# A change to a kernel

A Trainium2 kernel in raw Bass for eight cores. Each change is traced through the code before it is run; then its result is given, and at the end why.

## The inputs

From the reference program:

~~~python
kernel_name = 'mk_seq_preln_d1_jaxref_1024_d74f6b'
def setup_inputs(seed: int = 0):
    np.random.seed(seed)
    _w = jnp.asarray
    def _L0_attn_setup():
        import math
        import jax, jax.numpy as jnp
        import numpy as np
        HEADS = 16
        REL_WINDOW = 128
        key = jax.random.key(seed)
        k1, k2, k3, k4, k5 = jax.random.split(key, 5)
        b, s, d = (2, 2048, 1024)
        hd = d // HEADS
        R = 2 * REL_WINDOW + 1
        return {'x': jax.random.normal(k1, (b, s, d), dtype=jnp.float32), 'Wqkv': jax.random.normal(k2, (3 * d, d), dtype=jnp.float32) * (1.0 / math.sqrt(d)), 'bqkv': jax.random.normal(k3, (3 * d,), dtype=jnp.float32) * 0.02, 'Wr': jax.random.normal(k4, (R, hd), dtype=jnp.float32) * (1.0 / math.sqrt(hd)), 'br': jax.random.normal(k5, (R,), dtype=jnp.float32) * 0.02}
    _L0_attn_in = _L0_attn_setup()
    def _L0_ffn_setup():
        import jax, jax.numpy as jnp
        import numpy as np
        H_DIM, E_DIM = (1024, 512)
        N_SHARED, N_ROUTED, TOP_K = (2, 16, 4)
        B, S = (4, 2048)
        key = jax.random.key(seed)
        ks = jax.random.split(key, 6)
        sc = 1.0 / np.sqrt(H_DIM)
        ec = 1.0 / np.sqrt(E_DIM)
        return {'x': jax.random.normal(ks[0], (B, S, H_DIM), dtype=jnp.float32), 'shared_up': jax.random.uniform(ks[1], (N_SHARED, E_DIM, H_DIM), jnp.float32, -sc, sc), 'shared_down': jax.random.uniform(ks[2], (N_SHARED, H_DIM, E_DIM), jnp.float32, -ec, ec), 'routed_up': jax.random.uniform(ks[3], (N_ROUTED, E_DIM, H_DIM), jnp.float32, -sc, sc), 'routed_down': jax.random.uniform(ks[4], (N_ROUTED, H_DIM, E_DIM), jnp.float32, -ec, ec), 'router_w': jax.random.uniform(ks[5], (N_ROUTED, H_DIM), jnp.float32, -sc, sc)}
    _L0_ffn_in = _L0_ffn_setup()
    _d = {
        "L0_attn_x": _L0_attn_in["x"],
        "L0_attn_Wqkv": _L0_attn_in["Wqkv"],
        "L0_attn_bqkv": _L0_attn_in["bqkv"],
        "L0_attn_Wr": _L0_attn_in["Wr"],
        "L0_attn_br": _L0_attn_in["br"],
        "L0_ffn_shared_up": _L0_ffn_in["shared_up"],
        "L0_ffn_shared_down": _L0_ffn_in["shared_down"],
        "L0_ffn_routed_up": _L0_ffn_in["routed_up"],
        "L0_ffn_routed_down": _L0_ffn_in["routed_down"],
        "L0_ffn_router_w": _L0_ffn_in["router_w"],
    }
    _x0 = _d["L0_attn_x"]
    _d["L0_attn_x"] = jax.random.normal(jax.random.fold_in(jax.random.key(seed), 1), (4, 4096, 1024), dtype=_x0.dtype)
    del _x0
    return _d
~~~

## The kernel

This version passes the check below. Parts that the changes do not touch are left out, as marked.

~~~python
import contextlib
import numpy as np
import ml_dtypes
import concourse.bass as bass
import concourse.mybir as mybir
from concourse.bass_utils import run_bass_kernel_spmd
F32 = mybir.dt.float32
BF16 = mybir.dt.bfloat16
I32 = mybir.dt.int32
U32 = mybir.dt.uint32
AF = mybir.ActivationFunctionType
ALU = mybir.AluOpType
AX = mybir.AxisListType
BF = ml_dtypes.bfloat16
D, S, NQ = 1024, 4096, 2048
NE, ED = 16, 512
EPS = 1e-5
MSLACK = 24.0
ROW = 1060
NTILE = 47
SLOTS = NTILE * 256
SKIP = 1 << 20
GROUPS = [("k", 0), ("k", 1), ("q", 0), ("q", 1), ("k", 2), ("q", 2), ("k", 3), ("q", 3),
          ("k", 4), ("k", 5), ("k", 6), ("k", 7)]
NJ = 8 * len(GROUPS)
def projection_events():
    per_group = [4, 2, 2, 2, 2, 2, 2, 2, 4, 4, 2, 0]
    ev, t = [("T", i) for i in range(4)], 4
# ... lines 29 to 53 left out
ORDER = [chunk_order(b) for b in range(4)]
def band_parts(b, kc):
    out = []
    for qt in range(4 * b, 4 * b + 4):
# ... lines 58 to 67 left out
def build_program():
    nc = bass.Bass("TRN2", target_bir_lowering=False)
    es = contextlib.ExitStack()
    din = lambda n, s, dt=F32: nc.dram_tensor(n, s, dt, kind="ExternalInput")
    x_i = din("x", [S, D])
    wq_i, wk_i, wv_i = din("wq", [128, 8192]), din("wk", [128, 8192]), din("wv", [128, 8192])
    bq_i, bk_i, bv_i = din("bq", [128, 8]), din("bk", [128, 8]), din("bv", [1, D])
    wr_i, br_i = din("wr", [64, 512]), din("br", [1, 512])
# ... lines 76 to 80 left out
    indk_i = din("indk", [34, S], BF16)
# ... lines 82 to 85 left out
    pcol_i = din("pcol", [128, 1])
    tid_i = din("tid", [128, 16], I32)
    slot_i = din("slot0", [256, ROW // 2], I32)
    wall_i = din("wall", [18 * 128, 8192])
# ... lines 90 to 96 stand in the diff
    xd_hbm = nc.dram_tensor("xd_hbm", [SLOTS, ROW // 2], I32)
    wbf_hbm = nc.dram_tensor("wbf_hbm", [NE * 128, 8192], BF16)
    sbt = lambda n, s, dt: es.enter_context(nc.sbuf_tensor(n, s, dt))
    r1 = sbt("r1", [128, 32768], BF16)
# ... lines 101 to 114 stand in the diff
    io48 = sbt("io48_sb", [128, 48], F32)
    io8 = sbt("io8_sb", [128, 8], F32)
    pcol = sbt("pcol_sb", [128, 1], F32)
    tid = sbt("tid_sb", [128, 16], I32)
    wedge = sbt("wedge", [128, 256], BF16)
    selq = sbt("selq_sb", [128, 128], BF16)
    bq = sbt("bq_sb", [128, 8], F32)
    bk8 = sbt("bk8_sb", [128, 8], F32)
    bea = sbt("bea_sb", [32, 1], F32)
    beb = sbt("beb_sb", [32, 1], F32)
    epsc = sbt("epsc", [128, 1], F32)
    bst = sbt("bst", [128, 24], F32)
    mv = sbt("mv", [128, 6], F32)
    sd = sbt("sd", [128, 3], F32)
    kmx = sbt("kmx", [16, 8], F32)
    nsc = sbt("nsc", [32, 16], F32)
    mv2 = sbt("mv2", [128, 32], F32)
    rs2 = sbt("rs2", [128, 16], F32)
    rcp = sbt("rcp", [128, 8], F32)
# ... lines 134 to 139 left out
    BANK = [S0[:, 0:512], S0[:, 512:1024], S1[:, 0:512], S1[:, 512:1024]]
    MA, MB = MISC[:, 0:512], MISC[:, 512:1024]
    MH = [MA, MB]
    def f32v(t, off, n):
        return t[:, off:off + 2 * n].bitcast(F32)
    xn_t = r1
    wk_s, wq_s, wv_s = r2[:, 0:8192], r2[:, 8192:16384], r3
    xin = [f32v(r7, 2048 * i, 1024) for i in range(3)]
    xnb = [r7[:, 6144 + 1024 * i:7168 + 1024 * i] for i in range(2)]
    kst = [r8[:, 512 * i:512 * i + 512] for i in range(4)]
    sq = [r8[:, 2048 + 512 * i:2560 + 512 * i] for i in range(2)]
    vst = [r8[:, 3072 + 1040 * i:4112 + 1040 * i] for i in range(2)]
    bvb = f32v(r8, 5152, 1024)
    wrf = r4[:, 20480:21504].bitcast(F32)
# ... lines 154 to 157 left out
    nq = f32v(r4, 12288, 2048)
    hi = r4[:, 16384:18432]
    lo = r4[:, 18432:20480]
    kp = [[r2[:, p * 8192 + h * 4096:p * 8192 + (h + 1) * 4096] for h in range(2)] for p in range(2)]
# ... lines 162 to 168 stand in the diff
    xrs = r7[:, 9216:10240]
    h_t = [f32v(r1, 2048 * t, 1024) for t in range(16)]
    xt = [r3[:, c * 2048:(c + 1) * 2048] for c in range(4)] + [r8[:, c * 2048:(c + 1) * 2048] for c in range(4)]
    wsh = [r2[:, 0:8192], r2[:, 8192:16384]]
# ... lines 173 to 175 left out
    rf = lambda off, n: f32v(r7, 2 * off, n)
    pr_ = rf(0, 256)
    gt_ = rf(256, 256)
    mk_ = r7[:, 1024:1280]
    mx_ = rf(640, 128)
    ix_ = r7[:, 1536:1792].bitcast(U32)
# ... lines 182 to 186 left out
    pos = r7[:, 2 * 3328:2 * 3392].bitcast(I32)
    te_ = rf(3392, 128)
    oh48 = rf(3600, 768)
    idw = r7[:, 2 * 4368:2 * 4416].bitcast(I32)
    idf = rf(4416, 48)
    ef_ = rf(4480, 48)
    wb = [r1[:, 0:8192], r1[:, 8192:16384], r2[:, 0:8192], r2[:, 8192:16384]]
    yb = [[f32v(r1, 16384 + 4096 * i + 2048 * h, 1024) for h in range(2)] for i in range(2)]
    xd = [r4[:, 2 * ROW * i:2 * ROW * (i + 1)] for i in range(3)]
# ... lines 196 to 207 stand in the diff
    kdone = lambda gi: sum(1 for k, _ in GROUPS[:gi] if k == "k")
    qdone = lambda gi: sum(1 for k, _ in GROUPS[:gi] if k == "q")
    RPSTEP = [2, 4, 6, 8, 12, 14, 16, 18]
    EPSTEP = [5, 9]
# ... lines 212 to 215 left out
    rp0 = [s["r0s"], s["r0t"]]
    def wait_pair(E, ch):
        if ch == 0:
            E.wait_ge(s["k0l"], 16 * 8)
        else:
            E.wait_ge(kql[ch % 2], 16 * (8 + 6 * (ch // 2) if ch % 2 else 6 * (ch // 2)))
    def wait_band(E, B):
        if B == 0:
            E.wait_ge(s["b0l"], 32)
        else:
            E.wait_ge(bl[B % 2], 32 * ((B + 1) // 2))
    def wait_rp_store(E, B, g):
        if B == 0:
            E.wait_ge(rp0[g], 16)
        else:
# ... lines 231 to 240 stand in the diff
            E.dma_start(out=dst, in_=src).then_inc(s["cst"], 16)
# ... lines 242 to 261 stand in the diff
                E.wait_ge(s["qkm"], 32 * (B - 1))
# ... lines 263 to 286 stand in the diff
                    band_load(B + 1, g)
            if B >= 29:
                for u in range(4):
                    t = 4 * (B - 29) + u
                    E.wait_ge(s["lxn"], t + 1)
                    E.dma_start(out=xr_hbm.ap()[t * 128:(t + 1) * 128, 0:512], in_=xrs.bitcast(I32)).then_inc(s["xrd"], 16)
        for t in range(12, 16):
            E.wait_ge(s["lxn"], t + 1)
            E.dma_start(out=xr_hbm.ap()[t * 128:(t + 1) * 128, 0:512], in_=xrs.bitcast(I32)).then_inc(s["xrd"], 16)
        E.wait_ge(s["mkv"], 2)
        E.dma_start(out=bass.AP(xr_hbm, 512, [[ROW // 2, 128], [64 * ROW, 16], [1, 18]]),
                    in_=r4[:, 21684:22260].bitcast(I32).rearrange("p (a b) -> p a b", a=16)).then_inc(s["tls"], 16)
        E.wait_ge(s["tls"], 16)
        E.wait_ge(s["xrd"], 16 * 16)
        def out_store(t):
            E.wait_ge(s["dvd"], 2 * t + 2)
            E.dma_start(out=out_d.ap()[t * 128:(t + 1) * 128, :], in_=h_t[t]).then_inc(s["sto"], 16)
# ... lines 304 to 313 left out
        for j in range(NTILE):
            if j >= 3:
                E.wait_ge(s["tm2"], 2 * (j - 2))
                E.wait_ge(s["ggv"], j - 2)
# ... lines 318 to 320 left out
            E.dma_start(out=xd[j % 3].bitcast(I32).rearrange("p (a b) -> p a b", a=2),
                        in_=bass.AP(xd_hbm, b0 * ROW // 2, [[ROW // 2, 128], [64 * ROW, 2], [1, ROW // 2]])).then_inc(xdl[j % 3], 16)
        E.wait_ge(s["sto"], 16 * 16)
        E.wait_ge(s["odz"], 16 * 2)
# ... lines 325 to 354 stand in the diff
        for h in range(2):
            E.dma_start(out=qp[0][h][0:64, :], in_=q_hbm.ap()[0, h * 64:(h + 1) * 64, :]).then_inc(s["k0l"], 16)
            E.dma_start(out=kp[0][h][0:64, :], in_=k_hbm.ap()[0, h * 64:(h + 1) * 64, :]).then_inc(s["k0l"], 16)
            E.dma_start(out=kp[0][h][64:98, :], in_=indk_i.ap()).then_inc(s["k0l"], 16)
        E.wait_ge(s["zax"], 32)
        E.wait_ge(s["auxd"], 2)
        for row, src in ((0, hi), (1, lo)):
            E.dma_start(out=bass.AP(aux_hbm, row * NQ, [[34 * NQ, 16], [1, NQ]]), in_=src[0:16, :]).then_inc(s["axs"], 16)
            E.dma_start(out=bass.AP(aux_hbm, (2 + 16 * row) * NQ, [[34 * NQ, 16], [NQ + 128, 16], [1, 128]]),
                        in_=src[16:32, :].rearrange("p (a b) -> p a b", a=16)).then_inc(s["axs"], 16)
        E.wait_ge(s["axs"], 64)
        for h in range(2):
            E.dma_start(out=qp[0][h][64:98, :], in_=aux_hbm.ap()[h]).then_inc(s["k0l"], 16)
        def v_part(q):
# ... lines 369 to 408 stand in the diff
                        in_=wall_i.ap()[128:256, q * 4096:(q + 1) * 4096]).then_inc(s["w1l"], 16)
        E.wait_ge(s["xdi"], 16 * NTILE)
        E.wait_ge(s["wcs"], 16 * 64)
        E.wait_ge(s["psv"], 1)
        for t in range(16):
            E.wait_ge(rgl[t % 5], 16 * (t // 5 + 1))
            for k in range(4):
                E.indirect_dma_start(out=xd_hbm.ap()[:, :],
                                     out_offset=bass.IndirectOffsetOnAxis(ap=pos[:, 4 * t + k:4 * t + k + 1], axis=0),
                                     in_=ring[t % 5].bitcast(I32), in_offset=None).then_inc(sc[t % 5], 16)
        last_row = E.to_reg(NE * 128 - 1)
        def weights(j):
            l = j % 4
            if j >= 4:
                E.wait_ge(s["dm2"], 2 * (j - 3))
            elif l < 2:
# ... lines 425 to 433 left out
        for j in range(NTILE):
# ... lines 435 to 438 left out
            for half in range(2):
                E.wait_ge(s["yv" if half == 0 else "ya"], j + 1)
                E.indirect_dma_start(out=out_d.ap()[:, :],
                                     out_offset=bass.IndirectOffsetOnAxis(
                                         ap=gid[:, (j % 4) * 2 + half:(j % 4) * 2 + half + 1], axis=0),
                                     in_=yb[j % 2][half], in_offset=None, compute_op=ALU.add).then_inc(sa[j % 2], 16)
    def tensor_program(E):
        def mm(dst, lhsT, rhs, start, stop):
            return E.matmul(dst, lhsT, rhs, start=start, stop=stop, skip_group_check=True)
        E.wait_ge(s["wrm"], 1)
        mm(MB[0:32, :], ones[0:64, 0:32], wrsq[0:64, :], True, True).then_inc(s["wrr"], 1)
        E.wait_ge(s["cst"], 16 * 14)
        for kind, j in events:
            if kind == "T":
                E.wait_ge(s["xnv"], j + 1)
# ... lines 454 to 459 left out
                    op = E.transpose(dst[:, c * 128:(c + 1) * 128], xnb[j % 2][:, c * 128:(c + 1) * 128], iden[:, :])
                op.then_inc(s["tpd"], 1)
            elif kind == "S":
# ... lines 463 to 474 stand in the diff
                gi, fc = divmod(j, 8)
                E.wait_ge(s["sqv"], j + 1)
                if fc == 0:
                    E.wait_ge(s["nrk"], kdone(gi))
                    E.wait_ge(s["nrq"], qdone(gi))
                op = mm(PVt[0:16, 0:512], selq[:, fc * 16:(fc + 1) * 16], sq[j % 2], fc == 0, fc == 7)
                if GROUPS[gi][0] == "q":
                    op = mm(PVt[0:32, 512:1024], wedge[:, fc * 32:(fc + 1) * 32], kst[j % 4], fc == 0, fc == 7)
                op.then_inc(s["nmm"], 1)
        def rp_mm(B, u):
# ... lines 485 to 492 stand in the diff
            for half in range(2):
                for dc in range(8):
                    op = mm(SC[c % 2][:, half * 512:(half + 1) * 512], xn_t[:, dc * 4096 + c * 128:dc * 4096 + (c + 1) * 128],
                            wv_s[:, dc * 1024 + half * 512:dc * 1024 + (half + 1) * 512], dc == 0, dc == 7)
            op.then_inc(s["vmm"], 1)
# ... lines 498 to 502 left out
        E.wait_ge(s["vev"], 32)
        E.wait_ge(s["nrk"], 8)
        E.wait_ge(s["nrq"], 4)
        def epi_mm(B, h):
            E.wait_ge(s["pvc"], B + 1)
            if 2 * B + h:
                E.wait_ge(s["epm"], 2 * B + h)
            if B >= 29:
                E.wait_ge(s["xtv"], 4 * (B - 28))
# ... lines 512 to 514 left out
            op.then_inc(s["otm"], 1)
        def ln_mm(t):
            E.wait_ge(s["lxn"], t + 1)
            E.wait_ge(s["epm"], 2 * (28 + t // 4) + 2)
            if t:
                E.wait_ge(s["xtv"], t)
            dst = MB.bitcast(BF16)
            for c in range(8):
                op = E.transpose(dst[:, c * 128:(c + 1) * 128], xrs[:, c * 128:(c + 1) * 128], iden[:, :])
            op.then_inc(s["ltm"], 1)
        def pv(m):
# ... lines 526 to 537 stand in the diff
            for h in range(2):
                op = mm(PVt[0:65, h * 512:(h + 1) * 512], vp[p][:, kc * 130 + h * 65:kc * 130 + (h + 1) * 65],
                        pt[m % 4][:, h * 512:(h + 1) * 512], i == 0, i == 31)
            op.then_inc(s["pvm"], 1)
        for B in range(32):
            ch, b = divmod(B, 4)
            p = ch % 2
            if b == 0:
                wait_pair(E, ch)
            for i in range(32):
                n, kc = 32 * B + i, ORDER[b][i]
                if n >= 2:
                    E.wait_ge(s["ex"], n - 1)
                parts = band_parts(b, kc)
                for h in range(2):
                    op = mm(SC[n % 2][:, h * 512:(h + 1) * 512], kp[p][h][0:98, kc * 128:(kc + 1) * 128],
                            qp[p][h][0:98, b * 512:(b + 1) * 512], True, not parts)
                if parts:
                    wait_band(E, B)
                    if b in (0, 3):
                        E.wait_ge(s["bov"], 2 * ch + (1 if b == 0 else 2))
# ... lines 559 to 564 left out
                op.then_inc(s["qkm"], 1)
# ... lines 566 to 569 left out
                if i in RPSTEP and B + 1 < 32:
                    if i == RPSTEP[0] and b == 3:
                        wait_pair(E, ch + 1)
# ... lines 573 to 578 left out
        E.wait_ge(s["w0l"], 32)
        E.wait_ge(s["ex"], 1024)
        nu = 0
        def up(b, e):
            E.wait_ge(s["xtv"], 4 * b + 4)
# ... lines 584 to 600 left out
        E.wait_ge(s["xtv"], 16)
        E.wait_ge(s["zax"], 32)
        for t in range(16):
            for c in range(8):
                op = mm(MA[:, t * 16:(t + 1) * 16], xt[c][:, t * 128:(t + 1) * 128], wrt[:, c * 16:(c + 1) * 16],
                        c == 0, c == 7)
        op.then_inc(s["lgm"], 1)
        for b, e in UORD[3:5]:
            up(b, e)
        E.wait_ge(s["mkv"], 1)
        E.wait_ge(s["lgr"], 1)
# ... lines 612 to 618 stand in the diff
        op.then_inc(s["rkm"], 1)
        for b, e in UORD[5:]:
            up(b, e)
        for b in range(4):
            E.wait_ge(s["gl"], udone(b))
            for q in range(4):
                for half in range(2):
                    d = (b * 4 + q) * 2 + half
                    if d >= 2:
                        E.wait_ge(s["dvd"], d - 1)
                    else:
                        E.wait_ge(s["pvc"], 32)
                    for e in range(2):
                        for ec in range(4):
                            op = mm(PVt[:, half * 512:(half + 1) * 512],
                                    act[b][:, (e * 4 + ec) * 512 + q * 128:(e * 4 + ec) * 512 + (q + 1) * 128],
                                    wsh[e][:, 4096 + ec * 1024 + half * 512:4096 + ec * 1024 + (half + 1) * 512],
                                    e == 0 and ec == 0, e == 1 and ec == 3)
                    op.then_inc(s["dm"], 1)
        def turn(j):
            E.wait_ge(xdl[j % 3], 16 * (j // 3 + 1))
            for half in range(2):
                if j:
                    E.wait_ge(s["xdv" if half == 0 else "xda"], j)
                else:
                    E.wait_ge(s["psv"], 1)
                    E.wait_ge(s["epm"], 64)
                    E.wait_ge(s["xtv"], 16)
# ... lines 647 to 650 left out
                op.then_inc(s["tm2"], 1)
        def up2(j):
            E.wait_ge(s["xdv"], j + 1)
            E.wait_ge(s["xda"], j + 1)
            E.wait_ge(wl[j % 4], 16 * (j // 4 + 1))
            for g in range(2):
                if j:
                    E.wait_ge(s["gl2"], 2 * (j - 1) + g + 1)
# ... lines 659 to 664 left out
                op.then_inc(s["um2"], 1)
        def down2(j):
            E.wait_ge(s["gl2"], 2 * j + 2)
            for half in range(2):
                if j:
                    E.wait_ge(s["yv" if half == 0 else "ya"], j)
# ... lines 671 to 673 left out
                for hh in range(2):
                    for ec in range(4):
                        op = mm(dst[:, hh * 512:(hh + 1) * 512], ac2[j % 2][:, ec * 256 + half * 128:ec * 256 + half * 128 + 128],
                                wb[j % 4][:, 4096 + ec * 1024 + hh * 512:4096 + ec * 1024 + (hh + 1) * 512],
                                ec == 0, ec == 3)
                op.then_inc(s["dm2"], 1)
# ... lines 680 to 682 left out
        for j in range(NTILE):
            if j + 1 < NTILE:
                up2(j + 1)
            if j + 2 < NTILE:
                turn(j + 2)
            down2(j)
    def vector_program(E):
        E.memset(ones[:, :], 1.0)
        E.memset(epsc[:, :], EPS)
        for i in range(2):
            E.memset(bass.AP(r8, 3072 + 1040 * i + 64, [[8192, 128], [65, 16], [1, 1]]), 1.0)
# ... lines 694 to 706 stand in the diff
        E.wait_ge(s["wrr"], 1)
        E.reduce_max(nsc[0:32, 0:1], MB[0:32, :], axis=AX.X)
        E.drain().then_inc(s["ini"], 1)
        def stats(t):
            E.wait_ge(xl[t % 3], 16 * (t // 3 + 1))
            if t >= 3:
                E.wait_ge(s["sdd"], t - 2)
            E.bn_stats(bst[:, 0:6], xin[t % 3][:, 0:512])
            E.bn_stats(bst[:, 6:12], xin[t % 3][:, 512:1024])
# ... lines 716 to 718 left out
        def norm(t):
# ... lines 720 to 726 left out
            E.drain().then_inc(s["xnv"], 1)
# ... lines 728 to 732 left out
        for kind, j in events:
            if kind == "T":
# ... lines 735 to 738 left out
            elif kind == "S":
                E.wait_ge(s["kev"], j + 1)
                if j >= 2:
                    E.wait_ge(s["nmm"], j - 1)
                E.tensor_mul(sq[j % 2], kst[j % 4], kst[j % 4]).then_inc(s["sqv"], 1)
            elif j % 8 == 7 and GROUPS[j // 8][0] == "k":
                sl = GROUPS[j // 8][1]
                E.wait_ge(s["nmm"], j + 1)
# ... lines 747 to 757 stand in the diff
                E.wait_ge(vs[c % 2], 16 * (c // 2))
            E.tensor_add(vst[c % 2].rearrange("p (a b) -> p a b", a=16)[:, :, 0:64],
                         SC[c % 2][:, :].rearrange("p (a b) -> p a b", a=16),
                         bvb.rearrange("p (a b) -> p a b", a=16)).then_inc(s["vev"], 1)
# ... lines 762 to 765 left out
            elif c == 1:
# ... lines 767 to 777 left out
            elif c == 2:
                E.tensor_copy(hi[0:32, :], eg[0:32, :])
                E.drain().then_inc(s["auxd"], 1)
            elif c == 3:
# ... lines 782 to 788 stand in the diff
            wait_band(E, B)
            qt, th, col = (0, 0, 0) if B % 4 == 0 else (3, 2, 1)
            for h in range(2):
                o = ((qt * 2) + h) * 384 + th * 128
                op = E.tensor_scalar(band[B % 2][:, o:o + 128], band[B % 2][:, o:o + 128], ovr[:, col:col + 1], None, ALU.mult)
            E.drain().then_inc(s["bov"], 1)
        def pv_copy(B):
            E.wait_ge(s["pvm"], 32 * (B + 1))
            if B:
                E.wait_ge(s["otm"], 2 * B)
            E.tensor_copy(ob[0:65, :], PVt[0:65, :]).then_inc(s["pvc"], 1)
        def epi(B, h):
            ch, b = divmod(B, 4)
            n = 2 * B + h
            E.wait_ge(s["otm"], n + 1)
            src = MB.rearrange("p (a b) -> p a b", a=4)
            rc = rcp[:, 4 * h:4 * h + 4]
            E.reciprocal(rc.rearrange("p (a b) -> p a b", b=1), src[:, :, 64:65])
            E.drain()
            tv = tmp.rearrange("p (a b) -> p a b", a=4)
            E.tensor_mul(tv, src[:, :, 0:64], bass.AP(rcp, 4 * h, [[8, 128], [1, 4], [0, 64]])).then_inc(s["epm"], 1)
            E.drain()
# ... lines 811 to 817 stand in the diff
        def ln_stats(t):
            E.bn_stats(bst[:, 12:18], h_t[t][:, 0:512])
            E.bn_stats(bst[:, 18:24], h_t[t][:, 512:1024])
            E.drain()
            E.bn_aggr(mv2[:, 2 * t:2 * t + 2], bst[:, 12:24])
            E.drain().then_inc(s["st2"], 1)
        def ln_norm(t):
            E.wait_ge(s["rs2"], t + 1 if t < 12 else 13)
            if t:
                E.wait_ge(s["ltm"], t)
                E.wait_ge(s["xrd"], 16 * t)
            E.tensor_scalar(xrs, h_t[t], mv2[:, 2 * t:2 * t + 1], rs2[:, t:t + 1], ALU.subtract,
                            ALU.mult).then_inc(s["lxn"], 1)
        def ln_evict(t):
            E.wait_ge(s["ltm"], t + 1)
            src = MB.bitcast(BF16).rearrange("p (a b) -> p a b", a=8)
            E.tensor_copy(r3[:, :].rearrange("p (a b) -> p a b", a=4)[:, :, t * 128:(t + 1) * 128], src[:, 0:4, :])
            E.tensor_copy(r8[:, :].rearrange("p (a b) -> p a b", a=4)[:, :, t * 128:(t + 1) * 128],
                          src[:, 4:8, :]).then_inc(s["xtv"], 1)
        for B in range(32):
# ... lines 838 to 866 left out
        epi(31, 1)
        for t in range(12, 16):
            ln_stats(t)
        for t in range(12, 16):
# ... lines 871 to 879 stand in the diff
        E.wait_ge(s["lgm"], 1)
        E.reduce_max(rmx.rearrange("p (a b) -> p a b", b=1), v3(MA[:, 0:256], 16), axis=AX.X)
        E.drain()
        E.tensor_sub(v3(pr_, 16), v3(MA[:, 0:256], 16), view(960, [[1, 16], [0, 16]]))
# ... lines 884 to 957 left out
        for d in range(32):
            t, half = divmod(d, 2)
            E.wait_ge(s["dm"], d + 1)
            hv = h_t[t][:, half * 512:(half + 1) * 512]
            E.tensor_add(hv, hv, PVt[:, half * 512:(half + 1) * 512]).then_inc(s["dvd"], 1)
        def gates(j):
            E.wait_ge(xdl[j % 3], 16 * (j // 3 + 1))
            if j >= 4:
                E.wait_ge(sa[(j - 4) % 2], 32 * ((j - 4) // 2 + 1))
                E.wait_ge(s["ya"], j - 3)
# ... lines 968 to 976 left out
            E.drain().then_inc(s["ggv"], 1)
        def turned(j):
            E.wait_ge(s["tm2"], 2 * j + 1)
            if j >= 2:
                E.wait_ge(s["um2"], 2 * (j - 1))
            E.tensor_copy(xdt[j % 2].rearrange("p (a b) -> p a b", a=8)[:, :, 0:128],
                          MA.bitcast(BF16).rearrange("p (a b) -> p a b", a=8)).then_inc(s["xdv"], 1)
# ... lines 984 to 987 left out
        for j in range(NTILE):
# ... lines 989 to 991 left out
            E.wait_ge(s["dm2"], 2 * j + 1)
# ... lines 993 to 996 left out
            E.tensor_scalar(yb[j % 2][0], PVt[:, :], gte[:, 2 * (j % 4):2 * (j % 4) + 1], None, ALU.mult).then_inc(s["yv"], 1)
    def scalar_program(E):
        E.wait_ge(s["ini"], 1)
        def root(t):
            E.wait_ge(s["mvd"], t + 1)
            if t >= 3:
                E.wait_ge(s["xnv"], t - 2)
# ... lines 1004 to 1007 left out
        for kind, j in events:
# ... lines 1009 to 1014 left out
            elif kind == "S":
                gk = GROUPS[j // 8][0]
                E.wait_ge(s["kmm"], j + 1)
                if j >= 4:
                    E.wait_ge(ks[j % 4], 16 * (j // 4))
                    E.wait_ge(s["nmm"], j - 3)
                E.activation(kst[j % 4], BANK[j % 4], AF.Identity, bias=(bk8 if gk == "k" else bq)[:, j % 8:j % 8 + 1],
                             scale=0.125 if gk == "k" else 1.0).then_inc(s["kev"], 1)
            elif j % 8 == 7 and GROUPS[j // 8][0] == "q":
                sl = GROUPS[j // 8][1]
# ... lines 1025 to 1035 left out
        def rstd(t, n):
            E.wait_ge(s["st2"], t + n)
# ... lines 1038 to 1041 left out
            E.activation(r, r, AF.Exp, scale=-0.5).then_inc(s["rs2"], 1)
        for n in range(1024):
            B, i = divmod(n, 32)
            E.wait_ge(s["qkm"], n + 1)
            if n >= 4:
                E.wait_ge(s["pvm"], n - 3)
            E.activation(pt[n % 4], SC[n % 2][:, :], AF.Exp).then_inc(s["ex"], 1)
            if B >= 29 and i in RSSTEP:
                rstd(4 * (B - 29) + RSSTEP.index(i), 1)
        def gelu(b, e):
            for ec in range(4):
                u = 4 * UORD.index((b, e)) + ec
                E.wait_ge(s["um"], u + 1)
                E.activation(act[b][:, (e * 4 + ec) * 512:(e * 4 + ec + 1) * 512], BANK[u % 4], AF.Gelu).then_inc(s["gl"], 1)
# ... lines 1056 to 1063 left out
        def turned(j):
            E.wait_ge(s["tm2"], 2 * j + 2)
            if j >= 2:
                E.wait_ge(s["um2"], 2 * (j - 1))
            E.copy(xdt[j % 2].rearrange("p (a b) -> p a b", a=8)[:, :, 128:256],
                   MB.bitcast(BF16).rearrange("p (a b) -> p a b", a=8)).then_inc(s["xda"], 1)
        def gelu2(j):
            for g in range(2):
                E.wait_ge(s["um2"], 2 * j + g + 1)
                if j >= 2:
                    E.wait_ge(s["dm2"], 2 * (j - 1))
                E.activation(ac2[j % 2][:, g * 512:(g + 1) * 512], S0[:, g * 512:(g + 1) * 512], AF.Gelu).then_inc(s["gl2"], 1)
# ... lines 1076 to 1078 left out
        for j in range(NTILE):
# ... lines 1080 to 1083 left out
            E.wait_ge(s["dm2"], 2 * j + 2)
            E.wait_ge(s["ggv"], j + 1)
# ... lines 1086 to 1089 left out
            E.activation(yb[j % 2][1], S1[:, :], AF.Copy, scale=gte[:, 2 * (j % 4) + 1:2 * (j % 4) + 2]).then_inc(s["ya"], 1)
# ... lines 1091 to 1097 left out
    return nc
_CACHE = {}
def _prep_core_inputs(inputs, c):
    b, qh = c // 2, c % 2
# ... lines 1102 to 1107 stand in the diff
        wr = np.concatenate([np.repeat(Wr[0:1], 128, 0), Wr, np.repeat(Wr[256:257], 127, 0)], axis=0).T
        brp = np.concatenate([np.repeat(br[0:1], 128), br, np.repeat(br[256:257], 127)])[None, :]
        wea, web = np.zeros((128, 256), np.float32), np.zeros((128, 256), np.float32)
        selq = np.zeros((128, 128), BF)
# ... lines 1112 to 1118 left out
        bea, beb = np.zeros((32, 1), np.float32), np.zeros((32, 1), np.float32)
        bea[0:16], bea[16:32], beb[16:32] = br[256], br[0], br[256]
        su, sd = np.asarray(inputs["L0_ffn_shared_up"]), np.asarray(inputs["L0_ffn_shared_down"])
        ru, rd = np.asarray(inputs["L0_ffn_routed_up"]), np.asarray(inputs["L0_ffn_routed_down"])
        up = np.concatenate([su, ru], axis=0).transpose(0, 2, 1).reshape(18, 8, 128, 512)
        dn = np.concatenate([sd, rd], axis=0).transpose(0, 2, 1).reshape(18, 4, 128, 1024)
        wall = np.concatenate([up.transpose(0, 2, 1, 3).reshape(18, 128, 4096),
                               dn.transpose(0, 2, 1, 3).reshape(18, 128, 4096)], axis=2).reshape(18 * 128, 8192)
        wrt = np.asarray(inputs["L0_ffn_router_w"]).T.reshape(8, 128, 16).transpose(1, 0, 2).reshape(128, 128)
        slot = np.zeros((256, ROW), BF)
# ... lines 1129 to 1135 stand in the diff
            bv=np.ascontiguousarray(bqkv[:, 2].reshape(1, 1024)),
            wr=np.ascontiguousarray(wr), br=np.ascontiguousarray(brp.astype(np.float32)),
            wea=wea, web=web, bea=bea, beb=beb, selq=selq,
            iden=np.eye(128, dtype=BF), idenf=np.eye(128, dtype=np.float32),
            utri=np.triu(np.ones((128, 128)), 1).astype(BF), zaux=np.zeros((34, NQ), BF),
            wrt=np.ascontiguousarray(wrt), io16=bcast(np.arange(16)), io48=bcast(np.arange(48)),
            io8=bcast(256 * np.arange(8)), pcol=np.arange(128, dtype=np.float32)[:, None].copy(),
            tid=(np.arange(128)[:, None] + 128 * np.arange(16)[None, :]).astype(np.int32),
            slot0=np.ascontiguousarray(slot).view(np.int32), wall=np.ascontiguousarray(wall))
    indk = np.zeros((34, 32, 128), np.float32)
    indk[0:2] = 1.0
    for t in range(16):
        for kc in range(32):
            if kc < 16:
                left = kc < t - 1
            else:
                left = qh == 1 and not (kc == 31 and t == 0)
# ... lines 1153 to 1173 left out
~~~

## The check

Each version is built for the chip and then run in the instruction-level simulator with its race detector on. The run must end, and the outputs must be finite and agree with the reference within bounds. A version can fail by a data race, a semaphore race, a deadlock, NaN or inf, wrong values, a read of memory that it has not written, or a refusal by the build. The simulator fills memory that was never written with NaN and refuses most reads of bytes that still belong to an earlier tile.

## Change 1, to the kernel above

~~~diff
--- before.py
+++ after.py
@@ -90,7 +90,7 @@
     out_d = nc.dram_tensor("out", [NQ + 256, D], F32, kind="ExternalOutput")
     k_hbm = nc.dram_tensor("k_hbm", [8, 128, S], BF16)
     q_hbm = nc.dram_tensor("q_hbm", [8, 128, NQ], BF16)
-    v_hbm = nc.dram_tensor("v_hbm", [32, 128, 1040], BF16)
+    v_hbm = nc.dram_tensor("v_hbm", [8, 128, 4160], BF16)
     aux_hbm = nc.dram_tensor("aux_hbm", [16, 34, NQ], BF16)
     rp_hbm = nc.dram_tensor("rp_hbm", [2, 8, 128, 512], BF16)
     xr_hbm = nc.dram_tensor("xr_hbm", [NQ, ROW // 2], I32)
@@ -101,14 +101,14 @@
     r2 = sbt("r2", [128, 16384], BF16)
     r3 = sbt("r3", [128, 8192], BF16)
     r4 = sbt("r4", [128, 22656], BF16)
-    r7 = sbt("r7", [128, 10240], BF16)
+    r7 = sbt("r7", [128, 12288], BF16)
     r8 = sbt("r8", [128, 8192], BF16)
     iden = sbt("iden_sb", [128, 128], BF16)
     idenf = sbt("idenf_sb", [128, 128], F32)
     utri = sbt("utri_sb", [128, 128], BF16)
     ones = sbt("ones_sb", [128, 128], BF16)
-    brb = sbt("brb", [128, 388], F32)
-    wrp = sbt("wrp", [128, 388], BF16)
+    brb = sbt("brb", [128, 260], F32)
+    wrp = sbt("wrp", [128, 260], BF16)
     ovr = sbt("ovr_sb", [128, 2], F32)
     wrt = sbt("wrt_sb", [128, 128], BF16)
     io16 = sbt("io16_sb", [128, 16], F32)
@@ -162,7 +162,7 @@
     qp = [[r4[:, p * 4096 + h * 2048:p * 4096 + (h + 1) * 2048] for h in range(2)] for p in range(2)]
     vp = [r4[:, 8192 + p * 4160:8192 + (p + 1) * 4160] for p in range(2)]
     band = [r4[:, 16512 + p * 3072:16512 + (p + 1) * 3072] for p in range(2)]
-    rpst = r7[:, 0:2048]
+    rpst = [r7[:, 0:2048], r7[:, 10240:12288]]
     pt = [r7[:, 2048 + 1024 * i:3072 + 1024 * i] for i in range(4)]
     ob = f32v(r7, 6144, 1024)
     tmp = f32v(r7, 8192, 256)
@@ -196,12 +196,13 @@
     xdt = [r7[:, 2048 * i:2048 * (i + 1)] for i in range(2)]
     ac2 = [r3[:, 1024 * i:1024 * (i + 1)] for i in range(2)]
     names = ("cst gcs wkl wql wvl zax ini wrm wrr xnv mvd sdd tpd xev kmm kev sqv nmm nrk nrq c1a c1b auxd axs "
-             "vmm vev qkm ex pvm pvc otm epm epd rpm rpv bov st2 rs2 lxn ltm xtv xrd hl "
+             "vmm vev qkm ex pvm pvc otm epm epd rpm rpv bov st2 rs2 lxn ltm xtv xrd "
              "um gl dm dvd lgm lgr exr mkv rkm psv sto tls tld xdi wcs w0l w1l odz "
-             "tm2 xda xdv um2 gl2 dm2 ya yv ggv k0l r0s r0t b0l").split()
+             "tm2 xda xdv um2 gl2 dm2 ya yv ggv k0l r0s r0t b0l rpf").split()
     s = {n: es.enter_context(nc.semaphore("s_" + n)) for n in names}
     many = lambda n, k: [es.enter_context(nc.semaphore(f"s_{n}{i}")) for i in range(k)]
     xl, ks, vs, kql, vpl = many("xl", 3), many("ks", 4), many("vs", 2), many("kql", 2), many("vpl", 5)
+    wkp, wqp, hl = many("wkp", 8), many("wqp", 8), many("hlb", 4)
     rps, bl, rgl, sc, xdl, wl, sa = (many("rps", 2), many("bl", 2), many("rgl", 5), many("sc", 5), many("xdl", 3),
                                      many("wl", 4), many("sa", 2))
     events = projection_events()
@@ -231,10 +232,16 @@
             E.wait_ge(rps[g], 16 * B)
     tile_of = lambda j: (j % 4) * 12 + j // 4
     def sync_program(E):
+        def x_load(t):
+            if t >= 3:
+                E.wait_ge(s["xnv"], t - 2)
+            E.dma_start(out=xin[t % 3], in_=x_i.ap()[t * 128:(t + 1) * 128, :]).then_inc(xl[t % 3], 16)
+        for t in range(3):
+            x_load(t)
         for dst, src in ((iden[:, :], iden_i.ap()), (bq[:, :], bq_i.ap()), (bk8[:, :], bk_i.ap()),
                          (selq[:, :], selq_i.ap()), (wef[0], wea_i.ap()), (wef[1], web_i.ap()),
                          (wrf[0:64, :], wr_i.ap()), (bea[:, :], bea_i.ap()), (beb[:, :], beb_i.ap()),
-                         (brb[:, 0:385], bass.AP(br_i, 0, [[0, 128], [1, 385]])),
+                         (brb[:, 0:257], bass.AP(br_i, 128, [[0, 128], [1, 257]])),
                          (brsq[0:32, :], bass.AP(br_i, 0, [[0, 32], [1, 512]])),
                          (bvb, bass.AP(bv_i, 0, [[0, 128], [1, 1024]])),
                          (idenf[:, :], idenf_i.ap()), (ovr[:, :], ovr_i.ap())):
@@ -242,20 +249,26 @@
         for dst, src in ((utri[:, :], utri_i.ap()), (io16[:, :], io16_i.ap()), (io48[:, :], io48_i.ap()),
                          (io8[:, :], io8_i.ap()), (pcol[:, :], pcol_i.ap()), (tid[:, :], tid_i.ap())):
             E.dma_start(out=dst, in_=src).then_inc(s["gcs"], 16)
-        for j in range(NJ):
-            kind, sl = GROUPS[j // 8]
-            E.wait_ge(s["kev"], j + 1)
-            E.dma_start(out=(k_hbm if kind == "k" else q_hbm).ap()[j % 8, :, sl * 512:(sl + 1) * 512],
-                        in_=kst[j % 4]).then_inc(ks[j % 4], 16)
+        x_load(3)
+        x_load(4)
+        for ev, j in events:
+            if ev == "T" and j + 5 < 32:
+                x_load(j + 5)
+            elif ev == "S":
+                kind, sl = GROUPS[j // 8]
+                E.wait_ge(s["kev"], j + 1)
+                E.dma_start(out=(k_hbm if kind == "k" else q_hbm).ap()[j % 8, :, sl * 512:(sl + 1) * 512],
+                            in_=kst[j % 4]).then_inc(ks[j % 4], 16)
         for c in range(32):
             E.wait_ge(s["vev"], c + 1)
-            E.dma_start(out=v_hbm.ap()[c], in_=vst[c % 2]).then_inc(vs[c % 2], 16)
+            E.dma_start(out=bass.AP(v_hbm, c * 130, [[4160, 128], [128 * 4160, 8], [1, 130]]),
+                        in_=vst[c % 2].rearrange("p (a b) -> p a b", a=8)).then_inc(vs[c % 2], 16)
         def rp_store(B, g):
             E.wait_ge(s["rpv"], 8 * B + 4 * g + 4)
             if B >= 2:
                 wait_band(E, B - 2)
             E.dma_start(out=bass.AP(rp_hbm, ((B % 2) * 8 + 4 * g) * 65536, [[512, 128], [65536, 4], [1, 512]]),
-                        in_=rpst.rearrange("p (a b) -> p a b", a=4)).then_inc(rps[g], 16)
+                        in_=rpst[g].rearrange("p (a b) -> p a b", a=4)).then_inc(rps[g], 16)
         def band_load(B, g):
             wait_rp_store(E, B, g)
             if B >= 2:
@@ -263,24 +276,7 @@
             E.dma_start(out=band[B % 2][:, g * 1536:(g + 1) * 1536].rearrange("p (a b) -> p a b", a=4),
                         in_=bass.AP(rp_hbm, ((B % 2) * 8 + 4 * g) * 65536 + 128,
                                     [[511, 128], [65536, 4], [1, 384]])).then_inc(bl[B % 2], 16)
-        def pair_loads(ch):
-            p = ch % 2
-            if ch >= 2:
-                E.wait_ge(s["pvm"], 128 * (ch - 1))
-            for h in range(2):
-                if ch == 1:
-                    E.dma_start(out=kp[p][h][64:98, :], in_=indk_i.ap()).then_inc(kql[p], 16)
-                E.dma_start(out=qp[p][h][0:64, :], in_=q_hbm.ap()[ch, h * 64:(h + 1) * 64, :]).then_inc(kql[p], 16)
-                E.dma_start(out=qp[p][h][64:98, :], in_=aux_hbm.ap()[2 * ch + h]).then_inc(kql[p], 16)
-                E.dma_start(out=kp[p][h][0:64, :], in_=k_hbm.ap()[ch, h * 64:(h + 1) * 64, :]).then_inc(kql[p], 16)
-            E.dma_start(out=vp[p].rearrange("p (c n) -> p c n", c=32),
-                        in_=bass.AP(v_hbm, ch * 130, [[1040, 128], [128 * 1040, 32], [1, 130]])).then_inc(vpl[4], 16)
-        for c in range(2):
-            E.wait_ge(vs[c], 16 * 16)
-        E.wait_ge(s["axs"], 64)
         for B in range(32):
-            if B % 4 == 0 and B < 28:
-                pair_loads(B // 4 + 1)
             if B + 1 < 32:
                 for g in range(2):
                     rp_store(B + 1, g)
@@ -325,30 +321,21 @@
         for i in range(2):
             E.wait_ge(sa[i], 32 * len(range(i, NTILE, 2)))
     def gpsimd_program(E):
-        def x_load(t):
-            if t >= 3:
-                E.wait_ge(s["xnv"], t - 2)
-            E.dma_start(out=xin[t % 3], in_=x_i.ap()[t * 128:(t + 1) * 128, :]).then_inc(xl[t % 3], 16)
-        for t in range(3):
-            x_load(t)
-        for q in range(4):
-            E.dma_start(out=wk_s[:, q * 2048:(q + 1) * 2048], in_=wk_i.ap()[:, q * 2048:(q + 1) * 2048]).then_inc(
-                s["wkl"], 16)
-        for t in range(3, 8):
-            x_load(t)
-        for q in range(4):
-            E.dma_start(out=wq_s[:, q * 2048:(q + 1) * 2048], in_=wq_i.ap()[:, q * 2048:(q + 1) * 2048]).then_inc(
-                s["wql"], 16)
-        for t in range(8, 20):
-            x_load(t)
-        for q in range(4):
-            E.dma_start(out=wv_s[:, q * 2048:(q + 1) * 2048], in_=wv_i.ap()[:, q * 2048:(q + 1) * 2048]).then_inc(
-                s["wvl"], 16)
+        for q in range(8):
+            E.dma_start(out=wk_s[:, q * 1024:(q + 1) * 1024], in_=wk_i.ap()[:, q * 1024:(q + 1) * 1024]).then_inc(
+                wkp[q], 16)
+        E.wait_ge(s["kev"], 4)
+        for q in range(8):
+            E.dma_start(out=wq_s[:, q * 1024:(q + 1) * 1024], in_=wq_i.ap()[:, q * 1024:(q + 1) * 1024]).then_inc(
+                wqp[q], 16)
+        E.wait_ge(s["kev"], 32)
         E.dma_start(out=bass.AP(aux_hbm, 0, [[34 * NQ, 16], [1, 34 * NQ]]),
                     in_=bass.AP(zaux_i, 0, [[0, 16], [1, 34 * NQ]])).then_inc(s["zax"], 16)
         E.dma_start(out=wrt[:, :], in_=wrt_i.ap()).then_inc(s["zax"], 16)
-        for t in range(20, 32):
-            x_load(t)
+        for q in range(4):
+            E.wait_ge(s["kev"], 48 + 4 * q)
+            E.dma_start(out=wv_s[:, q * 2048:(q + 1) * 2048], in_=wv_i.ap()[:, q * 2048:(q + 1) * 2048]).then_inc(
+                s["wvl"], 16)
         for b in range(4):
             E.wait_ge(ks[b], 16 * NJ // 4)
         E.wait_ge(s["kmm"], NJ)
@@ -369,40 +356,60 @@
             for c in range(2):
                 E.wait_ge(vs[c], 16 * 4 * (q + 1))
             E.dma_start(out=vp[0][:, q * 1040:(q + 1) * 1040].rearrange("p (c n) -> p c n", c=8),
-                        in_=bass.AP(v_hbm, q * 8 * 128 * 1040, [[1040, 128], [128 * 1040, 8], [1, 130]])).then_inc(
-                vpl[q], 16)
+                        in_=bass.AP(v_hbm, q * 1040, [[4160, 128], [130, 8], [1, 130]])).then_inc(vpl[q], 16)
         v_part(0)
         for g in range(2):
             E.wait_ge(s["rpv"], 4 * g + 4)
             E.dma_start(out=bass.AP(rp_hbm, 4 * g * 65536, [[512, 128], [65536, 4], [1, 512]]),
-                        in_=rpst.rearrange("p (a b) -> p a b", a=4)).then_inc(rp0[g], 16)
+                        in_=rpst[g].rearrange("p (a b) -> p a b", a=4)).then_inc(rp0[g], 16)
             E.wait_ge(rp0[g], 16)
             E.dma_start(out=band[0][:, g * 1536:(g + 1) * 1536].rearrange("p (a b) -> p a b", a=4),
                         in_=bass.AP(rp_hbm, 4 * g * 65536 + 128, [[511, 128], [65536, 4], [1, 384]])).then_inc(s["b0l"], 16)
         for q in range(1, 4):
             v_part(q)
         E.wait_ge(s["vmm"], 32)
-        for t in range(16):
-            E.dma_start(out=h_t[t], in_=x_i.ap()[t * 128:(t + 1) * 128, :]).then_inc(s["hl"], 16)
-        for half in range(2):
+        for c in range(2):
+            E.wait_ge(vs[c], 16 * 16)
+        def h_load(t):
+            E.dma_start(out=h_t[t], in_=x_i.ap()[t * 128:(t + 1) * 128, :]).then_inc(hl[t // 4], 16)
+        def q_load(ch, h):
+            p = ch % 2
+            if ch >= 2:
+                E.wait_ge(s["pvm"], 128 * (ch - 1))
+            E.dma_start(out=qp[p][h][0:64, :], in_=q_hbm.ap()[ch, h * 64:(h + 1) * 64, :]).then_inc(kql[p], 16)
+            E.dma_start(out=qp[p][h][64:98, :], in_=aux_hbm.ap()[2 * ch + h]).then_inc(kql[p], 16)
+        def k_load(ch, h):
+            p = ch % 2
+            if ch == 1:
+                E.dma_start(out=kp[p][h][64:98, :], in_=indk_i.ap()).then_inc(kql[p], 16)
+            E.dma_start(out=kp[p][h][0:64, :], in_=k_hbm.ap()[ch, h * 64:(h + 1) * 64, :]).then_inc(kql[p], 16)
+        def v_load(ch, half):
+            o = 2080 * half
+            E.dma_start(out=vp[ch % 2][:, o:o + 2080], in_=v_hbm.ap()[ch, :, o:o + 2080]).then_inc(vpl[4], 16)
+        def cast(i):
+            e, q = divmod(i, 4)
+            E.dma_start(out=wbf_hbm.ap()[e * 128:(e + 1) * 128, q * 2048:(q + 1) * 2048],
+                        in_=wall_i.ap()[(e + 2) * 128:(e + 3) * 128, q * 2048:(q + 1) * 2048]).then_inc(s["wcs"], 16)
+        def slots(i):
+            E.dma_start(out=xd_hbm.ap()[i * 256:(i + 1) * 256, :], in_=slot_i.ap()).then_inc(s["xdi"], 16)
+        def shared0(q):
+            E.wait_ge(s["pvm"], 128 * 7)
+            E.dma_start(out=wsh[0][:, q * 4096:(q + 1) * 4096],
+                        in_=wall_i.ap()[0:128, q * 4096:(q + 1) * 4096]).then_inc(s["w0l"], 16)
+        def pads(half):
             E.dma_start(out=out_d.ap()[NQ + 128 * half:NQ + 128 * half + 128, :],
                         in_=bass.AP(zaux_i, 0, [[0, 128], [1, 2048]]).bitcast(F32)).then_inc(s["odz"], 16)
-        nw, nx = 0, 0
-        for B in range(1, 32):
-            E.wait_ge(s["qkm"], 32 * B)
-            while nw < 64 and nw < 64 * B // 28:
-                e, q = divmod(nw, 4)
-                E.dma_start(out=wbf_hbm.ap()[e * 128:(e + 1) * 128, q * 2048:(q + 1) * 2048],
-                            in_=wall_i.ap()[(e + 2) * 128:(e + 3) * 128, q * 2048:(q + 1) * 2048]).then_inc(s["wcs"], 16)
-                nw += 1
-            while nx < NTILE and nx < NTILE * B // 28 + 1:
-                E.dma_start(out=xd_hbm.ap()[nx * 256:(nx + 1) * 256, :], in_=slot_i.ap()).then_inc(s["xdi"], 16)
-                nx += 1
-            if B == 29:
-                E.wait_ge(s["pvm"], 128 * 7)
-                for q in range(2):
-                    E.dma_start(out=wsh[0][:, q * 4096:(q + 1) * 4096],
-                                in_=wall_i.ap()[0:128, q * 4096:(q + 1) * 4096]).then_inc(s["w0l"], 16)
+        jobs = [(2 + 8 * t, h_load, (t,)) for t in range(16)]
+        for ch in range(1, 8):
+            n = 128 * (ch - 1)
+            for h in range(2):
+                jobs += [(n + 20 + 8 * h, q_load, (ch, h)), (n + 52 + 12 * h, k_load, (ch, h)),
+                         (n + 84 + 12 * h, v_load, (ch, h))]
+        jobs += [(140 + 12 * i, cast, (i,)) for i in range(64)] + [(146 + 16 * i, slots, (i,)) for i in range(47)]
+        jobs += [(940 + 30 * q, shared0, (q,)) for q in range(2)] + [(130 + 4 * q, pads, (q,)) for q in range(2)]
+        for n, job, args in sorted(jobs, key=lambda j: j[0]):
+            E.wait_ge(s["qkm"], n + 1)
+            job(*args)
         E.wait_ge(s["pvm"], 1024)
         for q in range(2):
             E.dma_start(out=wsh[1][:, q * 4096:(q + 1) * 4096],
@@ -463,12 +470,12 @@
                 gk, sl = GROUPS[j // 8]
                 fc = j % 8
                 E.wait_ge(s["xev"], 4 * sl + 4)
-                E.wait_ge(s["wkl" if gk == "k" else "wql"], 64)
+                E.wait_ge((wkp if gk == "k" else wqp)[fc], 16)
                 if j >= 4:
                     E.wait_ge(s["kev"], j - 3)
                 w = wk_s if gk == "k" else wq_s
                 for c in range(8):
-                    op = mm(BANK[j % 4], w[:, c * 1024 + fc * 128:c * 1024 + (fc + 1) * 128],
+                    op = mm(BANK[j % 4], w[:, fc * 1024 + c * 128:fc * 1024 + (c + 1) * 128],
                             xn_t[:, c * 4096 + sl * 512:c * 4096 + (sl + 1) * 512], c == 0, c == 7)
                 op.then_inc(s["kmm"], 1)
             else:
@@ -485,8 +492,8 @@
             n = 8 * B + u
             qt, h = 4 * (B % 4) + u // 2, u % 2
             p = (B // 4) % 2
-            E.wait_ge(s["rpv"], n)
-            mm(MA[:, 0:385], qp[p][h][0:64, qt * 128:(qt + 1) * 128], wrp[0:64, 0:385], True, True).then_inc(s["rpm"], 1)
+            E.wait_ge(s["rpf"], n)
+            mm(MA[:, 0:257], qp[p][h][0:64, qt * 128:(qt + 1) * 128], wrp[0:64, 0:257], True, True).then_inc(s["rpm"], 1)
         E.wait_ge(s["wvl"], 64)
         for c in range(32):
             E.wait_ge(s["vev"], c - 1) if c >= 2 else E.wait_ge(s["kev"], NJ)
@@ -526,12 +533,10 @@
             ch, i = divmod(m, 128)
             b, i = divmod(i, 32)
             kc, p = ORDER[b][i], ch % 2
-            if m % 128 == 0:
-                if ch == 0:
-                    for q in range(4):
-                        E.wait_ge(vpl[q], 16)
-                else:
-                    E.wait_ge(vpl[4], 16 * ch)
+            if m < 32:
+                E.wait_ge(vpl[kc // 8], 16)
+            elif m % 128 == 0:
+                E.wait_ge(vpl[4], 32 * ch)
             if i == 0 and m:
                 E.wait_ge(s["pvc"], m // 32)
             E.wait_ge(s["ex"], m + 1)
@@ -612,7 +617,7 @@
         mm(MA[:, 0:256], utri[:, :], mk_, True, False)
         for t in range(15):
             n = 15 - t
-            rhs = bass.AP(r7, 1024 + t * 16, [[10240, 128], [0, n], [1, 16]])
+            rhs = bass.AP(r7, 1024 + t * 16, [[12288, 128], [0, n], [1, 16]])
             mm(MA[:, (t + 1) * 16:256].rearrange("p (a b) -> p a b", a=n), ones[:, :], rhs, False, t == 14)
         for t in range(16):
             op = mm(MA[:, 256:272], ones[:, :], mk_[:, t * 16:(t + 1) * 16], t == 0, t == 15)
@@ -694,13 +699,13 @@
         E.wait_ge(s["cst"], 16 * 14)
         E.tensor_mul(wrsq[0:64, :], wrf[0:64, :], wrf[0:64, :])
         E.tensor_sub(wedge[:, :], wef[0], wef[1])
-        E.tensor_scalar(wrp[0:64, 0:385], wrf[0:64, 0:385], wrf[0:64, 384:385], None, ALU.subtract)
+        E.tensor_scalar(wrp[0:64, 0:257], wrf[0:64, 128:385], wrf[0:64, 384:385], None, ALU.subtract)
         E.tensor_mul(brsq[0:32, :], brsq[0:32, :], brsq[0:32, :])
         E.tensor_copy(nsc[0:32, 8:9], beb[:, :])
         E.tensor_scalar(bk8[:, :], bk8[:, :], 0.125, None, ALU.mult)
-        E.tensor_copy(rcp[:, 0:1], brb[:, 384:385])
+        E.tensor_copy(rcp[:, 0:1], brb[:, 256:257])
         E.drain().then_inc(s["wrm"], 1)
-        E.tensor_scalar(brb[:, 0:385], brb[:, 0:385], rcp[:, 0:1], None, ALU.subtract)
+        E.tensor_scalar(brb[:, 0:257], brb[:, 0:257], rcp[:, 0:1], None, ALU.subtract)
         E.reduce_max(nsc[0:32, 1:2], brsq[0:32, :], axis=AX.X)
         E.tensor_sub(nsc[0:32, 2:3], bea[:, :], beb[:, :])
         E.drain().then_inc(s["ini"], 1)
@@ -747,11 +752,14 @@
                 E.reduce_max(kmx[0:16, sl:sl + 1], PVt[0:16, 0:512], axis=AX.X).then_inc(s["nrk"], 1)
         def rp_add(B, u):
             n = 8 * B + u
-            G = 2 * B + u // 4
+            g, o = u // 4, (u % 4) * 512
             E.wait_ge(s["rpm"], n + 1)
-            if G:
-                wait_rp_store(E, (G - 1) // 2, (G - 1) % 2)
-            E.tensor_add(rpst[:, (u % 4) * 512:(u % 4) * 512 + 385], MA[:, 0:385], brb[:, 0:385]).then_inc(s["rpv"], 1)
+            if B:
+                wait_rp_store(E, B - 1, g)
+            E.tensor_add(rpst[g][:, o + 128:o + 385], MA[:, 0:257], brb[:, 0:257]).then_inc(s["rpf"], 1)
+            E.drain()
+            E.tensor_copy(rpst[g][:, o:o + 128],
+                          bass.AP(r7, (0 if g == 0 else 10240) + o + 128, [[12288, 128], [0, 128]])).then_inc(s["rpv"], 1)
         for c in range(32):
             E.wait_ge(s["vmm"], c + 1)
             if c >= 2:
@@ -782,7 +790,8 @@
                 E.tensor_sub(lo[0:32, :], eg[0:32, :], hi[0:32, :])
                 E.drain().then_inc(s["auxd"], 1)
             elif c == 4:
-                E.memset(rpst.rearrange("p (a b) -> p a b", a=4)[:, :, 385:512], 0.0)
+                for g in range(2):
+                    E.memset(rpst[g].rearrange("p (a b) -> p a b", a=4)[:, :, 385:512], 0.0)
             if 14 <= c < 22:
                 rp_add(0, c - 14)
         def override(B):
@@ -811,7 +820,7 @@
             hv = bass.AP(r1, 4 * b * 2048, [[32768, 128], [1, 8192]]).bitcast(F32).rearrange("p (a b) -> p a b", a=4)
             hv = hv[:, :, (2 * ch + h) * 64:(2 * ch + h + 1) * 64]
             if ch == 0 and h == 0:
-                E.wait_ge(s["hl"], 16 * 16)
+                E.wait_ge(hl[b], 64)
             E.tensor_add(hv, hv, tv)
             if ch == 7:
                 E.drain()
@@ -871,9 +880,7 @@
             ln_norm(t)
             ln_evict(t)
         v3 = lambda a, n: a.rearrange("p (a b) -> p a b", a=n)
-        bc = lambda t, off, row, dims: bass.AP(t, off, [[row, 128]] + dims).bitcast(F32)
-        r7f = lambda off, dims: bass.AP(r7, 2 * off, [[10240, 128], [1, 2 * (10240 // 2 - off)]]).bitcast(F32)
-        base = bass.AP(r7, 0, [[10240, 128], [1, 10240]]).bitcast(F32)
+        base = bass.AP(r7, 0, [[12288, 128], [1, 10240]]).bitcast(F32)
         view = lambda off, dims: bass.AP(base.tensor, base.offset + off, [list(base.ap[0])] + dims)
         rmx, rsm, cnt, tex, cum, cum2, bas = (sm_[:, 0:16], sm_[:, 16:32], te_[:, 0:16], te_[:, 16:32], te_[:, 32:48],
                                               te_[:, 48:64], te_[:, 64:80])
@@ -1102,6 +1109,7 @@
     if "shared" not in _CACHE:
         W = np.asarray(inputs["L0_attn_Wqkv"], np.float32).reshape(16, 3, 64, 1024)
         lay = lambda w: np.ascontiguousarray(w.reshape(1024, 8, 128).transpose(2, 1, 0).reshape(128, 8192))
+        layf = lambda w: np.ascontiguousarray(w.reshape(8, 128, 8, 128).transpose(3, 0, 2, 1).reshape(128, 8192))
         bqkv = np.asarray(inputs["L0_attn_bqkv"], np.float32).reshape(16, 3, 64)
         Wr = np.asarray(inputs["L0_attn_Wr"], np.float32)
         br = np.asarray(inputs["L0_attn_br"], np.float32)
@@ -1129,7 +1137,7 @@
         slot[:, 1056:1058] = (NQ + np.arange(256, dtype=np.int32))[:, None].view(BF)
         bcast = lambda v: np.broadcast_to(np.asarray(v, np.float32), (128, len(v))).copy()
         _CACHE["shared"] = dict(
-            wq=lay(W[:, 0].reshape(1024, 1024)), wk=lay(W[:, 1].reshape(1024, 1024)),
+            wq=layf(W[:, 0].reshape(1024, 1024)), wk=layf(W[:, 1].reshape(1024, 1024)),
             wv=lay(W[:, 2].reshape(1024, 1024)),
             bq=np.ascontiguousarray(bqkv[:, 0].reshape(8, 128).T),
             bk=np.ascontiguousarray(bqkv[:, 1].reshape(8, 128).T),
~~~

### Trace

1. The hunks, in order.
   - `v_hbm` is reshaped to [8,128,4160].
   - `r7` grows to 12288 columns; `brb` and `wrp` shrink to 260.
   - `rpst` becomes two buffers, r7 0:2048 and 10240:12288.
   - Semaphores: `rpf`, `wkp`, `wqp` are added and `hl` becomes four.
   - x loads move from gpsimd to sync; k/q stores follow `events`; V stores take the new layout.
   - `pair_loads` leaves sync, along with its waits on `vs` and `axs`.
   - gpsimd loads weights in pieces and runs a sorted `jobs` list.
   - Tensor: weight waits per fc, fc-major indexing, 257-column rp matmuls, new `vpl` waits.
   - Vector: `rp_add` adds 257 columns and copies a broadcast; `hl[b]`; row pitch 12288.
   - Host: `layf`.

2. Space. r1+r2+r3+r4+r7+r8 are 65536+32768+16384+45312+24576+16384 = 200960 B. The other printed tensors add about 4.8 KB, giving about 205.7 KB against about 212,800 B. The change itself adds 4096−512−256 = 3328 B. Lines 134 to 139 are left out, so the total cannot be closed. Printed semaphores number 74+16+20+23 = 133 of the 256 on the core, of which some are reserved.

3. Weight layout. `layf` maps (fc,o,c,i) to (i,fc,c,o), so the column is fc*1024+c*128+o. The matmul reads `w[:, fc * 1024 + c * 128:...]`, which matches. Piece q is exactly fc=q, and `(wkp...)[fc]` reaches 16 once. The casting loads stay on gpsimd, as the Trainium skill's DMA page requires of a cast. The moved x loads are F32 to F32, legal from sync.

4. Can sync block on x loads while scalar needs a kst store? Sync at T j waits `xnv` j+3, which is norm(j+2). Scalar at S j needs the store of S j−4. Norm's place in the vector loop is in left-out lines (728 to 738). The printed limits: `xnb` has two buffers, so norm(j+2) can follow the transposes of T j; `xin` has three, so x_load(j+5) reuses j+2's slot. If norm(j+2) is issued at T j, sync waits for nothing after T j. If it is issued one T later and at most four S events intervene, their stores four back were issued before T j. For the start, x loads 0..2 and all fourteen `cst` loads precede x_load(3), so vector's `cst` wait is met. No printed line forces a cycle; this remains the least visible point.

5. V layout. Store c writes offset c*130 with `[[4160,128],[128*4160,8],[1,130]]`, which is v_hbm[a,p,c*130+b]. `v_part(q)` reads ch 0 at q*1040 over 8 chunks of 130; `v_load` reads halves of 2080. Both give vp column kc*130, the index `pv` uses. In `pv`, m<32 waits `vpl[kc//8]`. The 32 chunks of block 0 touch all four, so m from 32 to 127 is covered. For ch≥1, two DMAs per ch give 32*ch.

6. Can `vpl[4]` be met by the next pair's increments? v_load(ch+1,0) needs `qkm` 128ch+85. Tensor issues its pv stream a little behind QK, so pv(128ch), holding the wait for 32*ch, has been passed. For `kql`, ch 1 issues 4 DMAs per h, 8 total; later chs issue 6; `wait_pair` expects 8+6*(ch//2) and 6*(ch//2). Those agree. The next load on the same parity waits `pvm`, beyond the earlier pair's wait.

7. Buffer reuse by the jobs. q_load(ch≥2) waits `pvm` 128*(ch−1), when pair ch−2 is finished. k_load and v_load have no such line, but follow it in the sorted list (n+20 against n+52 and n+84) on the same queue, so the sequencer has passed that wait. Last loads for pair ch are k at n+64 and v at n+96. Tensor needs K and Q at step 2 of the preceding B, index 128ch−30, later than 128(ch−1)+64. No cycle.

8. Removed sync waits on `vs` and `axs`. Does band_load(1) overwrite `lo` (r4 18432:20480, band[1] from 19584) while the aux stores read it? Its order: band_load(1,g) waits `rps[g]`; that store waits `rpv`; vector's rp_add(1) waits `rp0[g]`; gpsimd issues that store after `E.wait_ge(s["axs"], 64)`. The chain closes it. v_load for ch≥1 follows the gpsimd waits on `vs[c]` at 256; k_hbm reads follow the `ks` waits.

9. rp arithmetic. Host columns 0..127 are copies of Wr[0], and column 128 is Wr[0] itself. So columns 0..127 of the sum equal column 128, which the broadcast at o+128 supplies. The kept brb columns start at DRAM offset 128; old 384 is new 256, in the shift and in `wrp`. 257 columns stay inside one bank.

10. rp ordering. `rpf` is raised by the add that reads MA, and the next rp matmul waits `rpf` n, so MA is free. Between add and copy stands `E.drain()`, so the copy's read of column o+128 is safe. `rpv` is on the copy, after the add. The store reads 512 columns: 0..384 from these two, 385..511 from the memset on both buffers at c==4, before c==14. Reuse: rp_add(B,g) waits the store of (B−1,g): `rp0[g]` for B=1, then 16*(B−1), 496−16=480 at B=31. r7 10240:12288 has no other printed user.

11. Residual loads. h_load waits follow `vmm` 32, as h_t covers xn_t. Tiles 4b..4b+3 raise `hl[b]` to 64; epi(b,0) of ch 0 waits that. Tile 4b+3 is issued at qkm 32b+27, before block b ends, so no cycle. Casts number 64, slots 47, pads 2, shared0 2, matching `wcs`, `xdi`, `odz`, `w0l`. Last job is 970, under 1024.

12. Literals. Visible r7 access patterns move to 12288, and `base` becomes a 6144-word pitch. The deleted `bc` and `r7f` have no printed use; lines 884 to 957 are left out. `kev` thresholds 48 to 60 are below 96, and V waits `wvl` 64 = 4 loads.

13. Weighing. No printed fault was found. The riskiest new access is band_load(1) over `lo` without its own `axs` wait, closed by `wait_rp_store(E, B - 1, g)` in `rp_add`. The remaining doubt is the left-out normalisation lookahead behind sync's x loads, a possible deadlock. The forecast is a pass.

Verdict before the run: it passes the check (chance of passing: 82 in 100).

### Result

The version passed the check. It also gave the right result on a Trainium2 chip.

## Why change 1 passed

A near version failed with a semaphore race:

~~~text
SemaphoreRace: DVE (I-17775) waits for semaphore $142 s_hl >= 64, which can be met by Pool (I-1067) (incremented it to 16), Pool (I-1069) (incremented it to 32), Pool (I-1071) (incremented it to 48), Pool (I-1076) (incremented it to 64) and also by Pool (I-1069) (incremented it to 32), Pool (I-1071) (incremented it to 48), Pool (I-1076) (incremented it to 64), Pool (I-1081) (incremented it to 80): on hardware the wait may pass after either.
~~~

From that version to this one:

~~~diff
--- before.py
+++ after.py
@@ -197,5 +197,5 @@
     ac2 = [r3[:, 1024 * i:1024 * (i + 1)] for i in range(2)]
     names = ("cst gcs wkl wql wvl zax ini wrm wrr xnv mvd sdd tpd xev kmm kev sqv nmm nrk nrq c1a c1b auxd axs "
-             "vmm vev qkm ex pvm pvc otm epm epd rpm rpv bov st2 rs2 lxn ltm xtv xrd hl "
+             "vmm vev qkm ex pvm pvc otm epm epd rpm rpv bov st2 rs2 lxn ltm xtv xrd "
              "um gl dm dvd lgm lgr exr mkv rkm psv sto tls tld xdi wcs w0l w1l odz "
              "tm2 xda xdv um2 gl2 dm2 ya yv ggv k0l r0s r0t b0l rpf").split()
@@ -203,5 +203,5 @@
     many = lambda n, k: [es.enter_context(nc.semaphore(f"s_{n}{i}")) for i in range(k)]
     xl, ks, vs, kql, vpl = many("xl", 3), many("ks", 4), many("vs", 2), many("kql", 2), many("vpl", 5)
-    wkp, wqp = many("wkp", 8), many("wqp", 8)
+    wkp, wqp, hl = many("wkp", 8), many("wqp", 8), many("hlb", 4)
     rps, bl, rgl, sc, xdl, wl, sa = (many("rps", 2), many("bl", 2), many("rgl", 5), many("sc", 5), many("xdl", 3),
                                      many("wl", 4), many("sa", 2))
@@ -372,5 +372,5 @@
             E.wait_ge(vs[c], 16 * 16)
         def h_load(t):
-            E.dma_start(out=h_t[t], in_=x_i.ap()[t * 128:(t + 1) * 128, :]).then_inc(s["hl"], 16)
+            E.dma_start(out=h_t[t], in_=x_i.ap()[t * 128:(t + 1) * 128, :]).then_inc(hl[t // 4], 16)
         def q_load(ch, h):
             p = ch % 2
@@ -821,5 +821,5 @@
             hv = hv[:, :, (2 * ch + h) * 64:(2 * ch + h + 1) * 64]
             if ch == 0 and h == 0:
-                E.wait_ge(s["hl"], 64 * (b + 1))
+                E.wait_ge(hl[b], 64)
             E.tensor_add(hv, hv, tv)
             if ch == 7:
~~~

The place where the near version broke is the residual load. The x tiles in `h_t` are now issued one by one from the `jobs` list at `2 + 8 * t`, while vector's `epi` adds into them block by block. This version gives each block of four tiles its own semaphore: `.then_inc(hl[t // 4], 16)` against `E.wait_ge(hl[b], 64)`. Four loads of 16 make 64, so the wait needs all four and no other load can supply the count.

The near version put all sixteen loads on `s["hl"]` and waited `64 * (b + 1)`. Its message shows the wait for 64 being met either by the four increments of I-1067, I-1069, I-1071 and I-1076, or by the last three of them plus I-1081. The fifth load is queued at `qkm` 35, and no printed line holds it until vector has passed block 0's wait or until the first four loads have landed. The DMA page states the rule: DMAs in flight together finish independently, so a count short of their total on a shared semaphore does not say which transfer landed. On a chip, `E.tensor_add(hv, hv, tv)` could then read a tile still loading, which is likely harm, not run.

The kernel before the change was safe on one semaphore because it waited for the total, `16 * 16`.

The trace in hindsight. The forecast was right. Step 11 decides it: `hl[b]` reaches 64 from tiles 4b to 4b+3 only. It recounted the values correctly but did not say why four semaphores are used.

Step 13 put the main risk at band_load(1) and not at the residual load, where the near version failed. It also shortens step 8: it names "band_load(1) over `lo` without its own `axs` wait" as closed by `wait_rp_store(E, B - 1, g)`; for B = 1 that line waits `rp0[g]`, and the order also needs gpsimd's `E.wait_ge(s["axs"], 64)` ahead of that store, as step 8 itself states.

Steps 2, 4 and 12 rested partly on left-out lines. The pass settles the doubt of step 4 (no deadlock) and step 2's open space total.

To carry over. When a bulk load that was waited for in full becomes staged loads with partial waits, check whether a later stage's DMA can raise the same semaphore before the earlier wait has passed and before the loads which that wait counts have all landed.
